# Stage order of the pipelined walk, the engine that builds the quad mask, and the DVE waits inside the layer-norm statistics

A Trainium2 kernel in raw Bass, reviewed for correctness before it was run.

## The reference

~~~python
import numpy as np
import jax
import jax.numpy as jnp
def _softmax(x, axis=-1):
    return jax.nn.softmax(x, axis=axis)
def _gelu(x):
    return jax.nn.gelu(x, approximate=True)
def _silu(x):
    return jax.nn.silu(x)
def _sigmoid(x):
    return jax.nn.sigmoid(x)
def _layernorm(x, axis=-1, eps=1e-05):
    m = jnp.mean(x, axis=axis, keepdims=True)
    v = jnp.var(x, axis=axis, keepdims=True)
    return (x - m) / jnp.sqrt(v + eps)
def _scatter_add(tgt, idx, src, axis=0):
    return tgt.at[idx].add(src)
def _segment_sum(src, seg, n):
    return jax.ops.segment_sum(src, seg, n)
kernel_name = 'mk_hybrid_d1_jaxref_r8_c6b708'
def setup_inputs(seed: int=0):
    np.random.seed(seed)
    _w = jnp.asarray
    def _L0_attn_a_setup():
        import jax, jax.numpy as jnp
        import numpy as np
        EMBED = 128
        HEADS = 16
        HEAD_DIM = EMBED // HEADS
        WIN = 32
        key = jax.random.key(seed)
        k0, k1, k2 = jax.random.split(key, 3)
        s = 0.02
        return {'x': jax.random.normal(k0, (4, 512, EMBED), dtype=jnp.float32), 'W_qkv': jax.random.normal(k1, (EMBED, 3 * EMBED), dtype=jnp.float32) * s, 'b_qkv': jnp.zeros((3 * EMBED,), dtype=jnp.float32), 'W_out': jax.random.normal(k2, (EMBED, EMBED), dtype=jnp.float32) * s, 'b_out': jnp.zeros((EMBED,), dtype=jnp.float32)}
    _L0_attn_a_in = _L0_attn_a_setup()
    def _L0_attn_b_setup():
        import jax, jax.numpy as jnp
        import numpy as np
        D_MODEL = 128
        NUM_HEADS = 16
        D_K = D_MODEL // NUM_HEADS
        key = jax.random.key(seed)
        k1, k2, k3, k4, k5 = jax.random.split(key, 5)
        scale = 1.0 / np.sqrt(D_MODEL)
        x = jax.random.normal(k1, (2, 1024, D_MODEL), dtype=jnp.float32)
        W_qkv = jax.random.normal(k2, (D_MODEL, 3 * D_MODEL), dtype=jnp.float32) * scale
        b_qkv = jax.random.normal(k3, (3 * D_MODEL,), dtype=jnp.float32) * 0.01
        W_out = jax.random.normal(k4, (D_MODEL, D_MODEL), dtype=jnp.float32) * scale
        b_out = jax.random.normal(k5, (D_MODEL,), dtype=jnp.float32) * 0.01
        return {'x': x, 'W_qkv': W_qkv, 'b_qkv': b_qkv, 'W_out': W_out, 'b_out': b_out}
    _L0_attn_b_in = _L0_attn_b_setup()
    def _L0_ffn_setup():
        import jax, jax.numpy as jnp
        import numpy as np
        N_EMBD = 128
        N_STATE = 512
        key = jax.random.key(seed)
        k_x, k_w1, k_b1, k_w2, k_b2 = jax.random.split(key, 5)
        x = jax.random.normal(k_x, (4, 256, N_EMBD), dtype=jnp.float32)
        w1 = jax.random.normal(k_w1, (N_EMBD, N_STATE), dtype=jnp.float32) * (1.0 / np.sqrt(N_EMBD))
        b1 = jax.random.normal(k_b1, (N_STATE,), dtype=jnp.float32) * 0.02
        w2 = jax.random.normal(k_w2, (N_STATE, N_EMBD), dtype=jnp.float32) * (1.0 / np.sqrt(N_STATE))
        b2 = jax.random.normal(k_b2, (N_EMBD,), dtype=jnp.float32) * 0.02
        return {'x': x, 'w1': w1, 'b1': b1, 'w2': w2, 'b2': b2}
    _L0_ffn_in = _L0_ffn_setup()
    _d = {'L0_attn_a_x': _L0_attn_a_in['x'], 'L0_attn_a_W_qkv': _L0_attn_a_in['W_qkv'], 'L0_attn_a_b_qkv': _L0_attn_a_in['b_qkv'], 'L0_attn_a_W_out': _L0_attn_a_in['W_out'], 'L0_attn_a_b_out': _L0_attn_a_in['b_out'], 'L0_attn_b_W_qkv': _L0_attn_b_in['W_qkv'], 'L0_attn_b_b_qkv': _L0_attn_b_in['b_qkv'], 'L0_attn_b_W_out': _L0_attn_b_in['W_out'], 'L0_attn_b_b_out': _L0_attn_b_in['b_out'], 'L0_ffn_w1': _L0_ffn_in['w1'], 'L0_ffn_b1': _L0_ffn_in['b1'], 'L0_ffn_w2': _L0_ffn_in['w2'], 'L0_ffn_b2': _L0_ffn_in['b2']}
    _x0 = _d['L0_attn_a_x']
    _d['L0_attn_a_x'] = jax.random.normal(jax.random.fold_in(jax.random.key(seed), 1), (2, 1024, 128), dtype=_x0.dtype)
    del _x0
    return _d
def reference(L0_attn_a_x, L0_attn_a_W_qkv, L0_attn_a_b_qkv, L0_attn_a_W_out, L0_attn_a_b_out, L0_attn_b_W_qkv, L0_attn_b_b_qkv, L0_attn_b_W_out, L0_attn_b_b_out, L0_ffn_w1, L0_ffn_b1, L0_ffn_w2, L0_ffn_b2):
    def _L0_attn_a_ref(x, W_qkv, b_qkv, W_out, b_out):
        import jax, jax.numpy as jnp
        import numpy as np
        EMBED = 128
        HEADS = 16
        HEAD_DIM = EMBED // HEADS
        WIN = 32
        B, L, C = x.shape
        pad_l = -L % WIN
        xp = jnp.pad(x, ((0, 0), (0, pad_l), (0, 0)))
        Lp = L + pad_l
        qkv = (xp @ W_qkv + b_qkv).reshape(B, Lp, 3, HEADS, HEAD_DIM)
        qkv = qkv.transpose(2, 0, 3, 1, 4)
        q, k, v = (qkv[0], qkv[1], qkv[2])
        step = WIN // 2
        Nw = (Lp - WIN) // step + 1
        win_idx = jnp.arange(Nw)[:, None] * step + jnp.arange(WIN)[None, :]
        def unfold(a):
            return a[:, :, win_idx, :].transpose(0, 1, 2, 4, 3)
        qw, kw, vw = (unfold(q), unfold(k), unfold(v))
        attn = jnp.einsum('bhndw,bhnew->bhnde', qw, kw) * HEAD_DIM ** (-0.5)
        attn = jax.nn.softmax(attn, axis=-1)
        o = jnp.einsum('bhnde,bhnew->bhndw', attn, vw)
        o = o.reshape(B, HEADS, -1, HEAD_DIM)
        o = o.transpose(0, 2, 1, 3).reshape(B, -1, C)
        o = o[:, :L]
        return o @ W_out + b_out
    def _L0_attn_b_ref(x, W_qkv, b_qkv, W_out, b_out):
        import jax, jax.numpy as jnp
        import numpy as np
        D_MODEL = 128
        NUM_HEADS = 16
        D_K = D_MODEL // NUM_HEADS
        B, S, _ = x.shape
        qkv = (jnp.einsum('bsd,de->bse', x, W_qkv) + b_qkv).reshape(B, S, NUM_HEADS, 3 * D_K)
        q, k, v = (qkv[..., :D_K], qkv[..., D_K:2 * D_K], qkv[..., 2 * D_K:])
        scores = jnp.einsum('bshd,bsgd->bshg', q, k) / np.sqrt(D_K)
        attn = jax.nn.softmax(scores, axis=-1)
        context = jnp.einsum('bshg,bsgd->bshd', attn, v).reshape(B, S, NUM_HEADS * D_K)
        return jnp.einsum('bsd,de->bse', context, W_out) + b_out
    def _L0_ffn_ref(x, w1, b1, w2, b2):
        import jax, jax.numpy as jnp
        import numpy as np
        N_EMBD = 128
        N_STATE = 512
        h = jax.nn.gelu(jnp.einsum('bse,eh->bsh', x, w1) + b1, approximate=False)
        return jnp.einsum('bsh,he->bse', h, w2) + b2
    x = L0_attn_a_x
    x = x + _L0_attn_a_ref(_layernorm(x, axis=-1), L0_attn_a_W_qkv, L0_attn_a_b_qkv, L0_attn_a_W_out, L0_attn_a_b_out)
    x = x + _L0_ffn_ref(_layernorm(x, axis=-1), L0_ffn_w1, L0_ffn_b1, L0_ffn_w2, L0_ffn_b2)
    x = x + _L0_attn_b_ref(_layernorm(x, axis=-1), L0_attn_b_W_qkv, L0_attn_b_b_qkv, L0_attn_b_W_out, L0_attn_b_b_out)
    x = x + _L0_ffn_ref(_layernorm(x, axis=-1), L0_ffn_w1, L0_ffn_b1, L0_ffn_w2, L0_ffn_b2)
    return x
_drawn_inputs = setup_inputs
def setup_inputs(seed=0):
    import zlib
    import numpy as np
    out = dict(_drawn_inputs(seed))
    spreads = {'L0_attn_a_b_qkv': (0.0, 0.8), 'L0_attn_a_b_out': (0.0, 0.1)}
    factors = {'L0_attn_a_W_qkv': 3.085,
     'L0_attn_a_W_out': 2.908,
     'L0_attn_b_b_qkv': 8.0,
     'L0_attn_b_b_out': 8.0,
     'L0_ffn_b1': 3.385}
    for name, (base, spread) in spreads.items():
        noise = np.random.default_rng([zlib.crc32(name.encode()), seed]).standard_normal(out[name].shape)
        drawn = base * np.exp(spread * noise) if base else spread * noise
        out[name] = jnp.asarray(drawn.astype(out[name].dtype))
    for name, factor in factors.items():
        out[name] = (out[name] * factor).astype(out[name].dtype)
    return out
~~~

## The kernel before

This version failed with a data race:

~~~text
RaceCondition: Serialization hazard (Pool instruction with Q7 core 0 reading SBUF partitions 32-47 then Pool instruction with Q7 core 2 reading SBUF partitions 32-47): the earlier instruction is Pool instruction #17 and engine Pool is only synchronized with Pool instructions through #15 when the current instruction issues; two Q7 cores both reading, or both writing, the same 16 SBUF partitions at the same time can corrupt data and hang the Pool engine (seen on trn2 hardware). Make the Pool engine wait for the earlier instruction's completion before it issues the current one.
Earlier instruction:
I-114 :  PL TensorCopy out=[dt.float32@quad_mask_set+1024:[[32, 32], [1, 32]]] in=[dt.float32@head_mask_set+4128:[[128, 32], [1, 32]]] 
Current instruction:
I-119 :  PL TensorTensor wait:S[ln_mv_a]>=1 out=[dt.float32@minus_a_set:[[2, 128], [1, 1]]] in=[dt.float32@mv_a_set:[[4, 128], [1, 1]], dt.float32@minus_one_set:[[1, 128], [1, 1]]] op=AluOpType.mult  update:S[ln_minus_a]++1
~~~

~~~python
from contextlib import ExitStack
import concourse.bass as bass
from concourse import mybir
P = 128
F32 = mybir.dt.float32
BF16 = mybir.dt.bfloat16
ALU = mybir.AluOpType
ACT = mybir.ActivationFunctionType
AX_X = mybir.AxisListType.X
HEADS = 16
HD = 8
WIN = 32
HOP = WIN // 2
EPS = 1e-5
SCALE = float(HD) ** -0.5
QUAD = 32
HQ = QUAD // HD
ROWS_PER_WIN = WIN
NW = P // ROWS_PER_WIN
GROUPS = WIN // HD
STEP = [("b_project", 6), ("b_scores_0", 5), ("b_residual", 6), ("b_scores_1", 5), ("b_softmax", 5),
        ("a_softmax", 1), ("a_front", 0), ("f2_up", 6), ("f1_up", 3), ("b_front", 4),
        ("b_context_0", 5), ("f2_down", 6), ("f1_down", 3), ("a_context", 2), ("b_context_1", 5),
        ("a_project", 2)]
LAG = max(d for _, d in STEP)
class Tile:
    def __init__(self, n, half):
        self.n, self.half = n, half
def wait(eng, sem, count):
    if isinstance(count, int) and count <= 0:
        return
    eng.wait_ge(sem, count)
def walk(eng, tiles, stages):
    def at(s):
        for name, lag in STEP:
            if name in stages and 0 <= s - lag < tiles:
                stages[name](Tile(s - lag, (s - lag) % 2))
    begin = LAG + 2
    for s in range(begin):
        at(s)
    with eng.Fori(0, (tiles - begin) // 2) as pair:
        for odd in range(2):
            for name, lag in STEP:
                if name in stages:
                    stages[name](Tile(pair * 2 + (begin + odd - lag), (begin + odd - lag) % 2))
    for s in range(begin + (tiles - begin) // 2 * 2, tiles + LAG):
        at(s)
def hybrid_block(nc, x, a_wqkv, a_bqkv, a_wout, a_bout, b_wqkv, b_bqkv, b_wout, b_bout,
                 f_w1, f_b1, f_w2, f_b2, out):
    B, L, C = x.shape
    FF = f_w1.shape[1]
    NF = FF // P
    TPB = L // P
    T = B * TPB
    assert C == P == HEADS * HD and NF * P == 512
    HOP_T = NW * HOP
    assert (L - P) // P * HOP_T + (NW - 1) * HOP + WIN <= L
    with ExitStack() as ctx:
        def sb(name, shape, dt=F32):
            return ctx.enter_context(nc.sbuf_tensor(name, shape, dt))
        def sem(name):
            return ctx.enter_context(nc.semaphore(name))
        xw = sb("xw", [P, T, C])
        xs = [sb(f"x{i}", [P, T, C]) for i in range(5)]
        wqkv_a, wout_a = sb("wqkv_a", [P, 3 * C]), sb("wout_a", [P, C])
        wqkv_b, wout_b = sb("wqkv_b", [P, 3 * C]), sb("wout_b", [P, C])
        w1, w2 = sb("w1", [P, FF]), sb("w2", [P, NF, C])
        BIAS = [("a_qkv", a_bqkv, 3 * C), ("a_out", a_bout, C), ("f1", f_b1, FF), ("f2", f_b2, C),
                ("b_qkv", b_bqkv, 3 * C), ("b_out", b_bout, C)]
        nb = sum(n for _, _, n in BIAS)
        bias32 = sb("bias32", [P, nb])
        bias_rest = sb("bias_rest", [P, nb])
        bias_part = sb("bias_part", [P, 3, nb], BF16)
        bias = sb("bias", [P, nb], BF16)
        at, bias_at = 0, {}
        for name, _, n in BIAS:
            bias_at[name] = slice(at, at + n)
            at += n
        ones = sb("ones", [P, P], BF16)
        minus_one, minus_half = sb("minus_one", [P, 1]), sb("minus_half", [P, 1])
        ident = sb("ident", [P, P])
        head_mask = sb("head_mask", [P, HEADS, HD])
        quad_mask = sb("quad_mask", [P, HQ, HD])
        LN = ("a", "f1", "b", "f2")
        sums = {k: sb(f"sums_{k}", [P, 2, 6]) for k in LN}
        mv = {k: sb(f"mv_{k}", [P, 2, 2]) for k in LN}
        spread = {k: sb(f"spread_{k}", [P, 2, 1]) for k in LN}
        minus = {k: sb(f"minus_{k}", [P, 2, 1]) for k in LN}
        rstd = {k: sb(f"rstd_{k}", [P, 2, 1]) for k in LN}
        shift = {k: sb(f"shift_{k}", [P, 2, 1]) for k in LN}
        xn = {k: sb(f"xn_{k}", [P, 2, C]) for k in LN}
        xnT = {k: sb(f"xnT_{k}", [P, 2, P]) for k in LN}
        q_a = sb("q_a", [P, 2, C])
        k_a = sb("k_a", [P, 2, NW, C])
        vT_a = sb("vT_a", [P, 2, P])
        gram = sb("gram", [P, 2, NW, HQ, HD])
        gram_own = sb("gram_own", [P, 2, NW, HQ, HD])
        logit = sb("logit", [P, NW, HD])
        logit_max = sb("logit_max", [P, NW])
        logit_low = sb("logit_low", [P, 2, NW, HD])
        e_a = sb("e_a", [P, 2, NW, HD])
        e_sum_a = sb("e_sum_a", [P, NW])
        e_inv_a = sb("e_inv_a", [P, 2, NW])
        e_diag = sb("e_diag", [P, 2, NW, HEADS, HD])
        eT = sb("eT", [P, 2, NW, P])
        o_a = sb("o_a", [P, 2, NW * GROUPS, HD])
        o_wide = sb("o_wide", [P, 2, NW * GROUPS, HQ, HD])
        o_turned = sb("o_turned", [P, 2, HQ, NW * GROUPS, HD])
        hT = {k: sb(f"hT_{k}", [P, 2, NF, P]) for k in ("f1", "f2")}
        qkv_b = sb("qkv_b", [P, 2, HEADS, 3, HD])
        HH = HEADS // 2
        qk = sb("qk", [P, 2, HH, HEADS, HD])
        pv = sb("pv", [P, 2, HH, HD, HEADS])
        s_b = sb("s_b", [P, HEADS, HEADS])
        s_max = sb("s_max", [P, HEADS])
        s_low = sb("s_low", [P, 2, HEADS, HEADS])
        p_b = sb("p_b", [P, 2, HEADS, HEADS])
        p_sum = sb("p_sum", [P, HEADS])
        p_inv = sb("p_inv", [P, HEADS])
        c_raw = sb("c_raw", [P, HEADS, HD])
        c_b = sb("c_b", [P, 2, HEADS, HD])
        cT_b = sb("cT_b", [P, 2, P])
        def bank(name):
            return ctx.enter_context(nc.psum_tensor(name, [P, 512], F32))
        ps_in, ps_gram, ps_eT, ps_out = bank("ps_in"), bank("ps_gram"), bank("ps_eT"), bank("ps_out")
        ps_f = {k: bank(f"ps_{k}") for k in ("f1", "f2")}
        ps_b = [bank("ps_b0"), bank("ps_b1")]
        n_early = 2
        xw_in = [sem("xw_first_in"), sem("xw_rest_in")]
        windows_loads = [16 * NW, 16 * NW * B]
        x_in = sem("x_in")
        w_in = {k: sem(f"w_{k}_in") for k in ("a_qkv", "a_out", "f", "b")}
        bias_in = sem("bias_in")
        bias_steps, bias_ready = sem("bias_steps"), sem("bias_ready")
        const_steps, scalars_ready = sem("const_steps"), sem("scalars_ready")
        ident_ready, masks_ready = sem("ident_ready"), sem("masks_ready")
        zeros_ready, ones_ready = sem("zeros_ready"), sem("ones_ready")
        ln_sums = {k: sem(f"ln_sums_{k}") for k in LN}
        ln_mv = {k: sem(f"ln_mv_{k}") for k in LN}
        ln_spread = {k: sem(f"ln_spread_{k}") for k in LN}
        ln_minus = {k: sem(f"ln_minus_{k}") for k in LN}
        ln_rstd = {k: sem(f"ln_rstd_{k}") for k in LN}
        ln_ready = {k: sem(f"ln_ready_{k}") for k in LN}
        xn_ready = {k: sem(f"xn_ready_{k}") for k in LN}
        xnT_psum = {k: sem(f"xnT_psum_{k}") for k in LN}
        xnT_ready = {k: sem(f"xnT_ready_{k}") for k in LN}
        x_ready = [x_in] + [sem(f"x{i}_ready") for i in range(1, 5)]
        qkv_psum_a, qk_ready_a, v_ready_a = sem("qkv_psum_a"), sem("qk_ready_a"), sem("v_ready_a")
        gram_psum, gram_ready, gram_own_ready = sem("gram_psum"), sem("gram_ready"), sem("gram_own_ready")
        logit_ready, logit_max_ready, logit_low_ready = (
            sem("logit_ready"), sem("logit_max_ready"), sem("logit_low_ready"))
        e_ready_a, e_sum_ready_a, e_inv_ready_a = sem("e_ready_a"), sem("e_sum_ready_a"), sem("e_inv_ready_a")
        e_diag_ready, eT_psum, eT_ready = sem("e_diag_ready"), sem("eT_psum"), sem("eT_ready")
        o_psum, o_ready, o_wide_ready, o_turned_ready = (
            sem("o_psum"), sem("o_ready"), sem("o_wide_ready"), sem("o_turned_ready"))
        y_psum = {k: sem(f"y_psum_{k}") for k in LN}
        h_psum = {k: sem(f"h_psum_{k}") for k in ("f1", "f2")}
        h_ready = {k: sem(f"h_ready_{k}") for k in ("f1", "f2")}
        qkv_psum_b, qkv_ready_b = sem("qkv_psum_b"), sem("qkv_ready_b")
        qk_ready_b = [sem("qk_ready_b0"), sem("qk_ready_b1")]
        s_ready = [sem("s_ready0"), sem("s_ready1")]
        s_max_ready, s_low_ready, p_ready = sem("s_max_ready"), sem("s_low_ready"), sem("p_ready")
        p_sum_ready, p_inv_ready = sem("p_sum_ready"), sem("p_inv_ready")
        pv_ready = [sem("pv_ready0"), sem("pv_ready1")]
        c_raw_ready = [sem("c_raw_ready0"), sem("c_raw_ready1")]
        c_ready, cT_psum, cT_ready = sem("c_ready"), sem("cT_psum"), sem("cT_ready")
        out_stored = sem("out_stored")
        LN_IN = {"a": None, "f1": 1, "b": 2, "f2": 3}
        FFN = {"f1": (1, 2), "f2": (3, 4)}
        x_rows = x.rearrange("b (i m j) c -> j m (b i) c", j=GROUPS, m=P // GROUPS)
        out_rows = out.rearrange("b (i m j) c -> (b i) j m c", j=GROUPS, m=P // GROUPS)
        block = ctx.enter_context(nc.Block())
        @block.sync
        def _(sp):
            def load_windows(first, last, done):
                for b in range(B):
                    lo, hi = max(first, b * TPB), min(last, (b + 1) * TPB)
                    if lo >= hi:
                        continue
                    for n in range(NW):
                        at = (lo - b * TPB) * HOP_T + n * HOP
                        src = x[b, at:at + WIN, :]
                        src = bass.AP(src.tensor, src.offset, [[C, WIN], [HOP_T * C, hi - lo], [1, C]])
                        sp.dma_start(xw[WIN * n:WIN * (n + 1), lo:hi, :], src).then_inc(done, 16)
            load_windows(0, n_early, xw_in[0])
            sp.dma_start(wqkv_a[:, :], a_wqkv).then_inc(w_in["a_qkv"], 16)
            load_windows(n_early, T, xw_in[1])
            sp.dma_start(wout_a[:, :], a_wout).then_inc(w_in["a_out"], 16)
            for j in range(GROUPS):
                sp.dma_start(xs[0][P // GROUPS * j:P // GROUPS * (j + 1), :, :], x_rows[j]).then_inc(x_in, 16)
            sp.dma_start(w1[:, :], f_w1).then_inc(w_in["f"], 16)
            sp.dma_start(w2[:, :, :], f_w2.rearrange("(k p) c -> p k c", p=P)).then_inc(w_in["f"], 16)
            sp.dma_start(wqkv_b[:, :], b_wqkv).then_inc(w_in["b"], 16)
            sp.dma_start(wout_b[:, :], b_wout).then_inc(w_in["b"], 16)
            def store(t):
                wait(sp, x_ready[4], t.n + 1)
                sp.dma_start(out_rows[t.n], xs[4][:, t.n, :]).then_inc(out_stored, 16)
            with sp.Fori(0, T) as t:
                store(Tile(t, None))
            sp.wait_ge(out_stored, 16 * T)
        @block.gpsimd
        def _(pool):
            nc.gpsimd.memset(ident[:, :], 0.0).then_inc(const_steps, 1)
            nc.gpsimd.memset(head_mask[:, :, :], 1.0).then_inc(const_steps, 1)
            nc.gpsimd.memset(k_a[:, :, :, :], 0.0).then_inc(zeros_ready, 1)
            nc.gpsimd.memset(bias[:, :], 0.0).then_inc(zeros_ready, 1)
            nc.gpsimd.memset(ones[:, :], 1.0).then_inc(ones_ready, 1)
            nc.gpsimd.memset(minus_one[:, :], -1.0).then_inc(scalars_ready, 1)
            nc.gpsimd.memset(minus_half[:, :], -0.5).then_inc(scalars_ready, 1)
            pool.wait_ge(const_steps, 2)
            nc.gpsimd.affine_select(out=ident[:, :], in_=ident[:, :], compare_op=ALU.not_equal, fill=1.0,
                                    base=0, pattern=[[-1, P]], channel_multiplier=1).then_inc(ident_ready, 1)
            nc.gpsimd.affine_select(out=head_mask[:, :, :], in_=head_mask[:, :, :], compare_op=ALU.is_ge,
                                    fill=0.0, base=0, pattern=[[-HD, HEADS], [0, HD]],
                                    channel_multiplier=1).then_inc(const_steps, 1)
            pool.wait_ge(const_steps, 3)
            nc.gpsimd.affine_select(out=head_mask[:, :, :], in_=head_mask[:, :, :], compare_op=ALU.is_ge,
                                    fill=0.0, base=HD - 1, pattern=[[HD, HEADS], [0, HD]],
                                    channel_multiplier=-1).then_inc(const_steps, 1)
            pool.wait_ge(const_steps, 4)
            for g in range(P // QUAD):
                last = nc.gpsimd.tensor_copy(quad_mask[QUAD * g:QUAD * (g + 1), :, :],
                                             head_mask[QUAD * g:QUAD * (g + 1), HQ * g:HQ * (g + 1), :])
            last.then_inc(masks_ready, 1)
            pool.wait_ge(scalars_ready, 2)
            def scales(k, t):
                h = t.half
                wait(pool, ln_mv[k], t.n + 1)
                wait(pool, xn_ready[k], t.n - 1)
                nc.gpsimd.tensor_tensor(minus[k][:, h, :], mv[k][:, h, 0:1], minus_one[:, :], ALU.mult
                                        ).then_inc(ln_minus[k], 1)
                wait(pool, ln_spread[k], t.n + 1)
                nc.gpsimd.tensor_tensor(rstd[k][:, h, :], spread[k][:, h, :], minus_half[:, :], ALU.pow
                                        ).then_inc(ln_rstd[k], 1)
                wait(pool, ln_minus[k], t.n + 1)
                wait(pool, ln_rstd[k], t.n + 1)
                nc.gpsimd.tensor_tensor(shift[k][:, h, :], minus[k][:, h, :], rstd[k][:, h, :], ALU.mult
                                        ).then_inc(ln_ready[k], 1)
            def front(k):
                return lambda t: scales(k, t)
            def a_softmax(t):
                wait(pool, gram_ready, t.n + 1)
                wait(pool, logit_ready, t.n - 1)
                nc.gpsimd.tensor_tensor(gram_own[:, t.half], gram[:, t.half],
                                        quad_mask[:, :, :].unsqueeze(1).broadcast_to([P, NW, HQ, HD]),
                                        ALU.mult).then_inc(gram_own_ready, 1)
                wait(pool, e_ready_a, t.n + 1)
                wait(pool, eT_psum, t.n - 1)
                nc.gpsimd.tensor_tensor(
                    e_diag[:, t.half],
                    e_a[:, t.half].unsqueeze(2).broadcast_to([P, NW, HEADS, HD]),
                    head_mask[:, :, :].unsqueeze(1).broadcast_to([P, NW, HEADS, HD]),
                    ALU.mult).then_inc(e_diag_ready, 1)
            def a_context(t):
                wait(pool, o_ready, t.n + 1)
                wait(pool, o_turned_ready, t.n - 1)
                nc.gpsimd.tensor_tensor(
                    o_wide[:, t.half],
                    o_a[:, t.half].unsqueeze(2).broadcast_to([P, NW * GROUPS, HQ, HD]),
                    quad_mask[:, :, :].unsqueeze(1).broadcast_to([P, NW * GROUPS, HQ, HD]),
                    ALU.mult).then_inc(o_wide_ready, 1)
            walk(pool, T, {"a_front": front("a"), "f1_up": front("f1"), "b_front": front("b"),
                           "f2_up": front("f2"), "a_softmax": a_softmax, "a_context": a_context})
        @block.scalar
        def _(act):
            at = 0
            for name, b, n in BIAS:
                act.dma_start(bias32[:, at:at + n], b.rearrange("(a n) -> a n", a=1).broadcast_to([P, n])
                              ).then_inc(bias_in, 16)
                at += n
            def normalise(k, t):
                src = xw if k == "a" else xs[LN_IN[k]]
                wait(act, ln_ready[k], t.n + 1)
                wait(act, xnT_psum[k], t.n - 1)
                nc.scalar.activation(xn[k][:, t.half, :], src[:, t.n, :], ACT.Identity,
                                     bias=shift[k][:, t.half, :], scale=rstd[k][:, t.half, :]
                                     ).then_inc(xn_ready[k], 1)
            def copy_xnT(k, t, psum, reader):
                wait(act, xnT_psum[k], t.n + 1)
                wait(act, reader, t.n - 1)
                nc.scalar.activation(xnT[k][:, t.half, :], psum, ACT.Copy).then_inc(xnT_ready[k], 1)
            def a_front(t):
                normalise("a", t)
                copy_xnT("a", t, ps_in[:, 3 * C:4 * C], qkv_psum_a)
                wait(act, qkv_psum_a, t.n + 1)
                wait(act, gram_psum, t.n - 1)
                if isinstance(t.n, int) and t.n == 0:
                    act.wait_ge(zeros_ready, 2)
                nc.scalar.activation(q_a[:, t.half, :], ps_in[:, 0:C], ACT.Copy)
                for n in range(NW):
                    rows = slice(WIN * n, WIN * (n + 1))
                    last = nc.scalar.activation(k_a[rows, t.half, n, :], ps_in[rows, C:2 * C], ACT.Copy)
                last.then_inc(qk_ready_a, 1)
                wait(act, o_psum, t.n - 1)
                nc.scalar.activation(vT_a[:, t.half, :], ps_in[:, 2 * C:3 * C], ACT.Copy
                                     ).then_inc(v_ready_a, 1)
                wait(act, gram_psum, t.n + 1)
                wait(act, gram_own_ready, t.n - 1)
                pg = ps_gram[:, :].rearrange("p (n c) -> p n c", n=NW)
                for g in range(P // QUAD):
                    rows = slice(QUAD * g, QUAD * (g + 1))
                    last = nc.scalar.activation(gram[rows, t.half].rearrange("p n h e -> p n (h e)"),
                                                pg[rows, :, rows], ACT.Copy)
                last.then_inc(gram_ready, 1)
            def a_softmax(t):
                wait(act, logit_low_ready, t.n + 1)
                wait(act, e_inv_ready_a, t.n - 1)
                wait(act, e_diag_ready, t.n - 1)
                nc.scalar.activation(e_a[:, t.half], logit_low[:, t.half], ACT.Exp, scale=SCALE
                                     ).then_inc(e_ready_a, 1)
                wait(act, eT_psum, t.n + 1)
                wait(act, o_psum, t.n - 1)
                nc.scalar.activation(eT[:, t.half].rearrange("p n c -> p (n c)"), ps_eT[:, :], ACT.Copy
                                     ).then_inc(eT_ready, 1)
            def up(k):
                def run(t):
                    normalise(k, t)
                    copy_xnT(k, t, ps_f[k][:, 0:P], h_psum[k])
                    wait(act, h_psum[k], t.n + 1)
                    wait(act, y_psum[k], t.n - 1)
                    nc.scalar.activation(hT[k][:, t.half].rearrange("p k c -> p (k c)"), ps_f[k][:, :],
                                         ACT.Gelu).then_inc(h_ready[k], 1)
                return run
            def b_front(t):
                ps = ps_b[t.half]
                normalise("b", t)
                copy_xnT("b", t, ps[:, 3 * C:4 * C], qkv_psum_b)
                wait(act, qkv_psum_b, t.n + 1)
                wait(act, c_ready, t.n - 1)
                nc.scalar.activation(qkv_b[:, t.half].rearrange("p h s d -> p (h s d)"), ps[:, 0:3 * C],
                                     ACT.Copy).then_inc(qkv_ready_b, 1)
            def b_softmax(t):
                wait(act, s_low_ready, t.n + 1)
                wait(act, c_raw_ready[1], t.n - 1)
                nc.scalar.activation(p_b[:, t.half], s_low[:, t.half], ACT.Exp, scale=SCALE
                                     ).then_inc(p_ready, 1)
            def b_project(t):
                wait(act, cT_psum, t.n + 1)
                wait(act, y_psum["b"], t.n - 1)
                nc.scalar.activation(cT_b[:, t.half, :], ps_b[t.half][:, 3 * C:4 * C], ACT.Copy
                                     ).then_inc(cT_ready, 1)
            walk(act, T, {"a_front": a_front, "a_softmax": a_softmax, "f1_up": up("f1"), "f2_up": up("f2"),
                          "b_front": b_front, "b_softmax": b_softmax, "b_project": b_project})
        @block.vector
        def _(dve):
            dve.wait_ge(bias_in, 16 * len(BIAS))
            dve.wait_ge(zeros_ready, 2)
            steps = 0
            src = bias32
            for k in range(3):
                nc.vector.tensor_copy(bias_part[:, k, :], src[:, :]).then_inc(bias_steps, 1)
                steps += 1
                dve.wait_ge(bias_steps, steps)
                row = slice(QUAD * k, QUAD * k + 1)
                last = nc.vector.tensor_copy(bias[row, :], bias_part[row, k, :])
                if k < 2:
                    nc.vector.tensor_tensor(bias_rest[:, :], src[:, :], bias_part[:, k, :],
                                            ALU.subtract).then_inc(bias_steps, 1)
                    steps += 1
                    dve.wait_ge(bias_steps, steps)
                    src = bias_rest
            last.then_inc(bias_ready, 1)
            def alone(eng):
                eng.wait_ge(zeros_ready, 1)
            def statistics(k, t):
                src = xw if k == "a" else xs[LN_IN[k]]
                if k != "a":
                    alone(dve)
                    wait(dve, x_ready[LN_IN[k]], t.n + 1)
                elif isinstance(t.n, int) and t.n in (0, n_early):
                    i = int(t.n > 0)
                    dve.wait_ge(xw_in[i], windows_loads[i])
                h = t.half
                done = t.n + 1 if isinstance(t.n, int) else dve.snap(t.n + 1)
                nc.vector.bn_stats(sums[k][:, h, :], src[:, t.n, :]).then_inc(ln_sums[k], 1)
                alone(dve)
                wait(dve, ln_sums[k], done)
                nc.vector.bn_aggr(mv[k][:, h, :], sums[k][:, h, :]).then_inc(ln_mv[k], 1)
                wait(dve, ln_mv[k], t.n + 1)
                wait(dve, ln_ready[k], t.n - 1)
                nc.vector.tensor_scalar_add(spread[k][:, h, :], mv[k][:, h, 1:2], EPS).then_inc(ln_spread[k], 1)
            def add_residual(k, t, src, dst, psum):
                wait(dve, y_psum[k], t.n + 1)
                if k == "a" and isinstance(t.n, int) and t.n == 0:
                    dve.wait_ge(x_in, 16 * GROUPS)
                nc.vector.tensor_tensor(xs[dst][:, t.n, :], psum, xs[src][:, t.n, :], ALU.add
                                        ).then_inc(x_ready[dst], 1)
            def a_front(t):
                statistics("a", t)
            def a_softmax(t):
                h = t.half
                wait(dve, gram_own_ready, t.n + 1)
                nc.vector.tensor_reduce(logit[:, :, :], gram_own[:, h].rearrange("p n h e -> p n e h"),
                                        AX_X, ALU.add).then_inc(logit_ready, 1)
                wait(dve, logit_ready, t.n + 1)
                nc.vector.tensor_reduce(logit_max[:, :], logit[:, :, :], AX_X, ALU.max
                                        ).then_inc(logit_max_ready, 1)
                wait(dve, logit_max_ready, t.n + 1)
                wait(dve, e_ready_a, t.n - 1)
                nc.vector.tensor_tensor(logit_low[:, h], logit[:, :, :],
                                        logit_max[:, :].unsqueeze(2).broadcast_to([P, NW, HD]),
                                        ALU.subtract).then_inc(logit_low_ready, 1)
                wait(dve, e_ready_a, t.n + 1)
                nc.vector.tensor_reduce(e_sum_a[:, :], e_a[:, h], AX_X, ALU.add).then_inc(e_sum_ready_a, 1)
                wait(dve, e_sum_ready_a, t.n + 1)
                nc.vector.reciprocal(e_inv_a[:, h, :], e_sum_a[:, :]).then_inc(e_inv_ready_a, 1)
            def a_context(t):
                wait(dve, o_psum, t.n + 1)
                wait(dve, e_inv_ready_a, t.n + 1)
                wait(dve, o_wide_ready, t.n - 1)
                nc.vector.tensor_tensor(
                    o_a[:, t.half].rearrange("p (j n) c -> p n j c", n=NW),
                    ps_out[:, 0:P].rearrange("p (n j c) -> p n j c", n=NW, j=GROUPS),
                    e_inv_a[:, t.half, :].unsqueeze(2).unsqueeze(3).broadcast_to([P, NW, GROUPS, HD]),
                    ALU.mult).then_inc(o_ready, 1)
            def a_project(t):
                wait(dve, o_wide_ready, t.n + 1)
                wait(dve, y_psum["a"], t.n - 1)
                nc.vector.transpose(o_turned[:, t.half].rearrange("p h m d -> p m h d"),
                                    o_wide[:, t.half]).then_inc(o_turned_ready, 1)
                add_residual("a", t, 0, 1, ps_out[:, C:2 * C])
            def up(k):
                return lambda t: statistics(k, t)
            def down(k):
                return lambda t: add_residual(k, t, *FFN[k], ps_f[k][:, 0:C])
            def b_scores(j):
                def run(t):
                    heads = slice(HH * j, HH * (j + 1))
                    q = qkv_b[:, t.half, heads, 0, :].unsqueeze(2).broadcast_to([P, HH, HEADS, HD])
                    k = ps_b[t.half][:, 0:3 * C].rearrange("p (h s d) -> p h s d", s=3, d=HD)[:, :, 1, :]
                    k = k.unsqueeze(1).broadcast_to([P, HH, HEADS, HD])
                    wait(dve, qkv_ready_b, t.n + 1)
                    nc.vector.tensor_tensor(qk[:, j], k, q, ALU.mult).then_inc(qk_ready_b[j], 1)
                    wait(dve, qk_ready_b[j], t.n + 1)
                    nc.vector.tensor_reduce(s_b[:, heads, :], qk[:, j], AX_X, ALU.add).then_inc(s_ready[j], 1)
                return run
            def b_softmax(t):
                h = t.half
                for j in range(2):
                    wait(dve, s_ready[j], t.n + 1)
                nc.vector.tensor_reduce(s_max[:, :], s_b[:, :, :], AX_X, ALU.max).then_inc(s_max_ready, 1)
                wait(dve, s_max_ready, t.n + 1)
                wait(dve, p_ready, t.n - 1)
                nc.vector.tensor_tensor(s_low[:, h], s_b[:, :, :],
                                        s_max[:, :].unsqueeze(2).broadcast_to([P, HEADS, HEADS]),
                                        ALU.subtract).then_inc(s_low_ready, 1)
            def b_context(j):
                def run(t):
                    h = t.half
                    heads = slice(HH * j, HH * (j + 1))
                    v = ps_b[h][:, 0:3 * C].rearrange("p (h s d) -> p d s h", s=3, d=HD)[:, :, 2, :]
                    v = v.unsqueeze(1).broadcast_to([P, HH, HD, HEADS])
                    p = p_b[:, h, heads, :].unsqueeze(2).broadcast_to([P, HH, HD, HEADS])
                    wait(dve, p_ready, t.n + 1)
                    nc.vector.tensor_tensor(pv[:, j], v, p, ALU.mult).then_inc(pv_ready[j], 1)
                    if j == 0:
                        nc.vector.tensor_reduce(p_sum[:, :], p_b[:, h], AX_X, ALU.add).then_inc(p_sum_ready, 1)
                    wait(dve, pv_ready[j], t.n + 1)
                    nc.vector.tensor_reduce(c_raw[:, heads, :], pv[:, j], AX_X, ALU.add
                                            ).then_inc(c_raw_ready[j], 1)
                    if j == 0:
                        wait(dve, p_sum_ready, t.n + 1)
                        nc.vector.reciprocal(p_inv[:, :], p_sum[:, :]).then_inc(p_inv_ready, 1)
                        return
                    wait(dve, p_inv_ready, t.n + 1)
                    for i in range(2):
                        wait(dve, c_raw_ready[i], t.n + 1)
                    wait(dve, cT_psum, t.n - 1)
                    nc.vector.tensor_tensor(c_b[:, h], c_raw[:, :, :],
                                            p_inv[:, :].unsqueeze(2).broadcast_to([P, HEADS, HD]),
                                            ALU.mult).then_inc(c_ready, 1)
                return run
            def b_residual(t):
                add_residual("b", t, 2, 3, ps_b[t.half][:, 0:C])
            def b_front(t):
                statistics("b", t)
            walk(dve, T, {"a_front": a_front, "a_softmax": a_softmax, "a_context": a_context,
                          "a_project": a_project, "f1_up": up("f1"), "f2_up": up("f2"),
                          "f1_down": down("f1"), "f2_down": down("f2"), "b_front": b_front,
                          "b_scores_0": b_scores(0), "b_scores_1": b_scores(1), "b_softmax": b_softmax,
                          "b_context_0": b_context(0), "b_context_1": b_context(1),
                          "b_residual": b_residual})
        @block.tensor
        def _(pe):
            pe.wait_ge(ident_ready, 1)
            pe.wait_ge(ones_ready, 1)
            def mm(psum, lhsT, rhs, start=False, stop=False):
                return nc.tensor.matmul(psum, lhsT, rhs, start=start, stop=stop)
            def turn(k, t, psum):
                wait(pe, xn_ready[k], t.n + 1)
                nc.tensor.transpose(psum, xn[k][:, t.half, :], ident[:, :]).then_inc(xnT_psum[k], 1)
            def first(t):
                return isinstance(t.n, int) and t.n == 0
            def a_front(t):
                wait(pe, v_ready_a, t.n)
                turn("a", t, ps_in[:, 3 * C:4 * C])
                wait(pe, xnT_ready["a"], t.n + 1)
                if first(t):
                    pe.wait_ge(w_in["a_qkv"], 16)
                    pe.wait_ge(bias_ready, 1)
                xT = xnT["a"][:, t.half, :]
                b = bias[:, bias_at["a_qkv"]]
                mm(ps_in[:, 0:2 * C], xT, wqkv_a[:, 0:2 * C], start=True)
                mm(ps_in[:, 0:2 * C], ones[:, :], b[:, 0:2 * C], stop=True)
                mm(ps_in[:, 2 * C:3 * C], wqkv_a[:, 2 * C:3 * C], xT, start=True)
                mm(ps_in[:, 2 * C:3 * C], b[:, 2 * C:3 * C], ones[:, :], stop=True).then_inc(qkv_psum_a, 1)
                wait(pe, qk_ready_a, t.n + 1)
                wait(pe, gram_ready, t.n)
                mm(ps_gram[:, :], q_a[:, t.half, :], k_a[:, t.half].rearrange("p n c -> p (n c)"),
                   start=True, stop=True).then_inc(gram_psum, 1)
            def a_softmax(t):
                wait(pe, e_diag_ready, t.n + 1)
                wait(pe, eT_ready, t.n)
                for n in range(NW):
                    last = nc.tensor.transpose(ps_eT[:, P * n:P * (n + 1)],
                                               e_diag[:, t.half, n].rearrange("p h e -> p (h e)"), ident[:, :])
                last.then_inc(eT_psum, 1)
            def a_context(t):
                wait(pe, eT_ready, t.n + 1)
                wait(pe, v_ready_a, t.n + 1)
                wait(pe, x_ready[1], t.n)
                for n in range(NW):
                    cols = slice(WIN * n, WIN * (n + 1))
                    last = mm(ps_out[:, cols], eT[:, t.half, n, :], vT_a[:, t.half, cols], start=True, stop=True)
                last.then_inc(o_psum, 1)
            def a_project(t):
                wait(pe, o_turned_ready, t.n + 1)
                wait(pe, o_ready, t.n + 1)
                if first(t):
                    pe.wait_ge(w_in["a_out"], 16)
                for i in range(HQ):
                    mm(ps_out[:, C:2 * C], o_turned[:, t.half, i].rearrange("p m d -> p (m d)"),
                       wout_a[:, :], start=i == 0)
                mm(ps_out[:, C:2 * C], ones[:, :], bias[:, bias_at["a_out"]], stop=True
                   ).then_inc(y_psum["a"], 1)
            def up(k):
                def run(t):
                    wait(pe, x_ready[FFN[k][1]], t.n)
                    turn(k, t, ps_f[k][:, 0:P])
                    if first(t):
                        pe.wait_ge(w_in["f"], 32)
                    wait(pe, xnT_ready[k], t.n + 1)
                    for i in range(NF):
                        cols = slice(P * i, P * (i + 1))
                        mm(ps_f[k][:, cols], w1[:, cols], xnT[k][:, t.half, :], start=True)
                        last = mm(ps_f[k][:, cols], bias[:, bias_at["f1"]][:, cols], ones[:, :], stop=True)
                    last.then_inc(h_psum[k], 1)
                return run
            def down(k):
                def run(t):
                    wait(pe, h_ready[k], t.n + 1)
                    for i in range(NF):
                        mm(ps_f[k][:, 0:C], hT[k][:, t.half, i, :], w2[:, i, :], start=i == 0)
                    mm(ps_f[k][:, 0:C], ones[:, :], bias[:, bias_at["f2"]], stop=True).then_inc(y_psum[k], 1)
                return run
            def b_front(t):
                ps = ps_b[t.half]
                wait(pe, x_ready[3], t.n - 1)
                turn("b", t, ps[:, 3 * C:4 * C])
                if first(t):
                    pe.wait_ge(w_in["b"], 32)
                wait(pe, xnT_ready["b"], t.n + 1)
                mm(ps[:, 0:3 * C], xnT["b"][:, t.half, :], wqkv_b[:, :], start=True)
                mm(ps[:, 0:3 * C], ones[:, :], bias[:, bias_at["b_qkv"]], stop=True).then_inc(qkv_psum_b, 1)
            def b_project(t):
                ps = ps_b[t.half]
                wait(pe, c_ready, t.n + 1)
                nc.tensor.transpose(ps[:, 3 * C:4 * C], c_b[:, t.half].rearrange("p h d -> p (h d)"),
                                    ident[:, :]).then_inc(cT_psum, 1)
                wait(pe, cT_ready, t.n + 1)
                mm(ps[:, 0:C], cT_b[:, t.half, :], wout_b[:, :], start=True)
                mm(ps[:, 0:C], ones[:, :], bias[:, bias_at["b_out"]], stop=True).then_inc(y_psum["b"], 1)
            walk(pe, T, {"a_front": a_front, "a_softmax": a_softmax, "a_context": a_context,
                         "a_project": a_project, "f1_up": up("f1"), "f2_up": up("f2"), "f1_down": down("f1"),
                         "f2_down": down("f2"), "b_front": b_front, "b_project": b_project})
_INS = ["L0_attn_a_x", "L0_attn_a_W_qkv", "L0_attn_a_b_qkv", "L0_attn_a_W_out", "L0_attn_a_b_out",
        "L0_attn_b_W_qkv", "L0_attn_b_b_qkv", "L0_attn_b_W_out", "L0_attn_b_b_out",
        "L0_ffn_w1", "L0_ffn_b1", "L0_ffn_w2", "L0_ffn_b2"]
def kernel(**inputs):
    import numpy as _np
    import concourse.bacc as _bacc
    from concourse import mybir as _mybir
    from concourse.bass_utils import run_bass_kernel_spmd as _run
    nc = _bacc.Bacc("TRN2", target_bir_lowering=False, num_devices=1)
    arrays, args = {}, []
    for name in _INS:
        a = _np.ascontiguousarray(inputs[name])
        arrays[f"in_{name}_dram"] = a
        args.append(nc.dram_tensor(f"in_{name}_dram", a.shape, _mybir.dt.from_np(a.dtype),
                                   kind="ExternalInput").ap())
    shape = inputs["L0_attn_a_x"].shape
    args.append(nc.dram_tensor("out_0_dram", shape, _mybir.dt.float32, kind="ExternalOutput").ap())
    hybrid_block(nc, *args)
    r = _run(nc, [arrays], core_ids=[0])
    return r.results[0]["out_0_dram"]
~~~

## The change

The version sets out to clear the Pool serialization hazard by building `quad_mask` with four ScalarE copies instead of four partial-partition Pool copies. Pool waits on `masks_ready` before it starts its walk. It also runs `a_context` ahead of `a_softmax` and `a_front` in each step, so that the attention output of tile s-2 is finished before ScalarE rewrites that half of `vT_a`. In the statistics, a one-column memset now carries the wait on `ln_sums`, replacing a dummy wait and a snapped register.

~~~diff
--- before.py
+++ after.py
@@ -18,11 +18,10 @@
 ROWS_PER_WIN = WIN
 NW = P // ROWS_PER_WIN
 GROUPS = WIN // HD
 STEP = [("b_project", 6), ("b_scores_0", 5), ("b_residual", 6), ("b_scores_1", 5), ("b_softmax", 5),
-        ("a_softmax", 1), ("a_front", 0), ("f2_up", 6), ("f1_up", 3), ("b_front", 4),
-        ("b_context_0", 5), ("f2_down", 6), ("f1_down", 3), ("a_context", 2), ("b_context_1", 5),
-        ("a_project", 2)]
+        ("a_context", 2), ("a_softmax", 1), ("a_front", 0), ("f2_up", 6), ("f1_up", 3), ("b_front", 4),
+        ("b_context_0", 5), ("f2_down", 6), ("f1_down", 3), ("a_project", 2), ("b_context_1", 5)]
 LAG = max(d for _, d in STEP)
 class Tile:
     def __init__(self, n, half):
         self.n, self.half = n, half
@@ -76,8 +75,9 @@
         for name, _, n in BIAS:
             bias_at[name] = slice(at, at + n)
             at += n
         ones = sb("ones", [P, P], BF16)
+        wait_carrier = sb("wait_carrier", [P, 1])
         minus_one, minus_half = sb("minus_one", [P, 1]), sb("minus_half", [P, 1])
         ident = sb("ident", [P, P])
         head_mask = sb("head_mask", [P, HEADS, HD])
         quad_mask = sb("quad_mask", [P, HQ, HD])
@@ -217,13 +217,10 @@
             nc.gpsimd.affine_select(out=head_mask[:, :, :], in_=head_mask[:, :, :], compare_op=ALU.is_ge,
                                     fill=0.0, base=HD - 1, pattern=[[HD, HEADS], [0, HD]],
                                     channel_multiplier=-1).then_inc(const_steps, 1)
             pool.wait_ge(const_steps, 4)
-            for g in range(P // QUAD):
-                last = nc.gpsimd.tensor_copy(quad_mask[QUAD * g:QUAD * (g + 1), :, :],
-                                             head_mask[QUAD * g:QUAD * (g + 1), HQ * g:HQ * (g + 1), :])
-            last.then_inc(masks_ready, 1)
             pool.wait_ge(scalars_ready, 2)
+            pool.wait_ge(masks_ready, 1)
             def scales(k, t):
                 h = t.half
                 wait(pool, ln_mv[k], t.n + 1)
                 wait(pool, xn_ready[k], t.n - 1)
@@ -267,8 +264,14 @@
             for name, b, n in BIAS:
                 act.dma_start(bias32[:, at:at + n], b.rearrange("(a n) -> a n", a=1).broadcast_to([P, n])
                               ).then_inc(bias_in, 16)
                 at += n
+            act.wait_ge(const_steps, 4)
+            for g in range(P // QUAD):
+                rows = slice(QUAD * g, QUAD * (g + 1))
+                last = nc.scalar.activation(quad_mask[rows, :, :], head_mask[rows, HQ * g:HQ * (g + 1), :],
+                                            ACT.Copy)
+            last.then_inc(masks_ready, 1)
             def normalise(k, t):
                 src = xw if k == "a" else xs[LN_IN[k]]
                 wait(act, ln_ready[k], t.n + 1)
                 wait(act, xnT_psum[k], t.n - 1)
@@ -370,12 +373,11 @@
                 elif isinstance(t.n, int) and t.n in (0, n_early):
                     i = int(t.n > 0)
                     dve.wait_ge(xw_in[i], windows_loads[i])
                 h = t.half
-                done = t.n + 1 if isinstance(t.n, int) else dve.snap(t.n + 1)
                 nc.vector.bn_stats(sums[k][:, h, :], src[:, t.n, :]).then_inc(ln_sums[k], 1)
-                alone(dve)
-                wait(dve, ln_sums[k], done)
+                wait(dve, ln_sums[k], t.n + 1)
+                nc.vector.memset(wait_carrier[:, :], 0.0)
                 nc.vector.bn_aggr(mv[k][:, h, :], sums[k][:, h, :]).then_inc(ln_mv[k], 1)
                 wait(dve, ln_mv[k], t.n + 1)
                 wait(dve, ln_ready[k], t.n - 1)
                 nc.vector.tensor_scalar_add(spread[k][:, h, :], mv[k][:, h, 1:2], EPS).then_inc(ln_spread[k], 1)
~~~

## The check

The check is the build for the chip, then a run in the instruction-level simulator with its race detector on. The run must end, and the outputs must be finite and agree with the reference within bounds. The ways it can end:

A. it passes
B. a data race: two accesses to the same memory (SBUF, PSUM or DRAM) that nothing orders, a PSUM bank conflict among them
C. a semaphore race: a wait that different increments can meet, or an increment or clear that is not ordered with a wait and can change what the wait sees
D. deadlock or hang: instructions wait on each other for ever, whether the build finds the cycle, the simulator stops, or the run times out
E. NaN or inf turns up in an output or on the way
F. wrong values: finite, but they differ from the reference by more than the check allows
G. a read of memory that was never written or still holds another tile's data, or an access out of bounds
H. the build refuses the kernel: no space, an operand or instruction that the hardware rules do not allow, or a check of the builder such as low-precision accumulation
I. the chip stops the program with an error

## The review, before the run

**Quad mask.** Pool makes four `const_steps` increments: two memsets and two `head_mask` selects. ScalarE waits `act.wait_ge(const_steps, 4)`, so `head_mask` is final when it is read. Four in-order copies write rows 0, 32, 64 and 96, and the last one increments `masks_ready`. Pool waits `pool.wait_ge(masks_ready, 1)` before any multiply by `quad_mask`. Pool reaches count 4 without needing ScalarE, so there is no cycle.

Every remaining Pool instruction spans all 128 partitions from partition 0. Each Q7 core therefore keeps to its own 16 partitions, and the reported hazard has no remaining source.

**Deadlock.** ScalarE's `a_front(s)` waits `o_psum >= s-1`, meaning `a_context(s-2)` has run on PE. In the old order PE reached `a_context` after `f1_up`. PE's `f1_up` needs ScalarE, which would still be inside `a_front`, so step 3 would have stuck. Now PE runs `a_context(s-2)` before `a_softmax` and `a_front`.

Its own inputs all come from earlier steps:
- `eT_ready` comes from step s-1 and `v_ready_a` from step s-2.
- `x_ready[1] >= n` comes from `a_project(n-1)` in step s-1.

The other waits point to an earlier step, an earlier stage, or the same stage in a consistent handoff. `b_front` needs `x_ready[3] >= n-1`, which `b_residual(s-6)` supplies earlier in the step. `a_project` on DVE waits on Pool's `a_context` and PE's last stage, and neither waits on anything DVE has left to do.

**Trip counts.** T=16, LAG=6 and `begin`=8. Eight static steps, four trips of two and six tail steps give every stage tiles 0..15 once. In the loop the smallest tile is 2, and halves match tile parity. The `first(t)` and `n_early` cases all fall in the static steps.

DMA counts agree: `xw_in` 64 and 128, `x_in` 64, `bias_in` 96, `w_in["f"]` and `w_in["b"]` 32, `out_stored` 256.

**Statistics.** `bn_stats` increments `ln_sums`. The memset of `wait_carrier` is held by `wait(dve, ln_sums[k], t.n + 1)`, and `bn_aggr` follows it on the in-order DVE queue, so `sums` is complete. `wait_carrier` is shared by four norms and has no reader. Each memset is followed by `bn_aggr` and `wait(dve, ln_mv[k], t.n + 1)`, which orders the next memset.

**`mv` reuse deserves the least trust.** `bn_aggr(n)` overwrites what Pool read for tile n-2, and `wait(dve, ln_ready[k], t.n - 1)` comes only afterwards. The order holds transitively:
- For `a`, `gram_own_ready >= n` comes from a Pool instruction after `scales` of tile n-1.
- For `f1` and `f2`, `y_psum[k] >= n` in the previous step's down stage depends on `xn` of tile n-1.
- For `b`, `qkv_ready_b >= n` in `b_scores_0` does the same.

These chains also hold in the tail steps.

**PSUM banks.** The eight tensors use eight banks.
- `ps_in` is rewritten after `v_ready_a >= n`.
- `ps_gram` is rewritten after `gram_ready >= n`, and `ps_eT` after `eT_ready >= n`.
- `ps_out` is rewritten after `x_ready[1] >= n`, and `y` is written only after `o_ready`.
- `ps_f` is rewritten after the residual of tile n-1.
- `ps_b[half]` passes from DVE to PE through `c_ready`, and the next `b_front` waits for the residual of tile n-2.

The Trainium skill's PSUM page says `first_mm` clears written bits over the bank. Each group closes before another starts in its bank, so no partial sum is lost.

**Double-buffered SBUF.** `vT_a`, `eT`, `e_diag`, `e_a`, `gram`, `gram_own`, `o_a`, `o_wide`, `o_turned`, `hT`, `p_b`, `c_b` and `cT_b` each wait for the tile n-2 reader. `e_inv_a` is safe in the new order, since `a_context(s-3)` ran a step earlier and DVE's `a_project(s-3)` then waited on `o_wide_ready`, which Pool raises only after its wait on `o_ready`.

**Layout and numerics.** Residual rows (j, n, d) match the `o_turned` columns. The mask values 0 and 1 copy exactly. Softmax subtracts the maximum, and the bias is split into three bf16 parts. The off-window rows of `k_a` are zeroed behind `zeros_ready`.

**Build.** The added tensor is one column. Partial-row ScalarE copies already exist for `k_a`. A memset carrying a register-valued wait is the only new form.

Chances: A 0.78, B 0.07, C 0.02, D 0.03, E 0.01, F 0.04, G 0.01, H 0.03, I 0.01.

Forecast: A

## The result

The version passed the check.

## Why

**The reported hazard.** The earlier run named a Pool copy in which core 0 read partitions 32-47, and a full-width Pool multiply in which core 2 read the same partitions. Pool was synchronized only through #15, and the copy was #17. In that version nothing waited on `masks_ready`.

Now the four copies are `nc.scalar.activation(quad_mask[rows, :, :], ...)`. Every remaining Pool instruction covers all 128 partitions, so the pairing of a narrow and a full-width Pool instruction is gone. The before and after runs decide this point.

**The mask data.** ScalarE waits `act.wait_ge(const_steps, 4)`. The four increments are two memsets and two `head_mask` selects, all on Pool. A wait for 3 would let ScalarE read `head_mask` while the second select still writes it.

On the reading side Pool has `pool.wait_ge(masks_ready, 1)`. Its first use of `quad_mask` also sits behind `gram_ready`, which ScalarE increments later in its own stream.

**The stage order.** Count step 3 in the old order. ScalarE has `a_front` of tile 3 before `f1_up` of tile 0. PE has `f1_up` of tile 0 before `a_context` of tile 1.

In `a_front`, ScalarE waits `wait(act, o_psum, t.n - 1)`, so it needs 2. The second increment belongs to PE's `a_context` of tile 1. PE would stop earlier, in `f1_up`, at `xn_ready["f1"] >= 1`, which ScalarE gives only after `a_front`. Each would hold what the other needs. This is not run, because the race was reported first.

In the new order PE reaches `a_context` of tile 1 before `a_softmax`, `a_front` and `f1_up`. Its waits are on `eT_ready` and `v_ready_a` at 2 and `x_ready[1]` at 1. All three are met by step 2.

**The statistics.** `bn_stats` increments `ln_sums`, the memset comes behind `wait(dve, ln_sums[k], t.n + 1)`, and `bn_aggr` follows the memset on the same queue. With no wait there, `bn_aggr` would read a result that the same engine had just written with nothing ordering the two. `wait_carrier` has no reader, and `wait(dve, ln_mv[k], t.n + 1)` comes before the next memset.

**Reuse of `mv`.** `bn_aggr` overwrites the half that Pool read two tiles before, and the `ln_ready` wait comes too late to guard it. The guard is indirect:
- For `a`, `gram_own_ready` in `a_softmax` follows Pool's scales of tile n-1.
- For `f1` and `f2`, the residual of tile n-1 depends on that tile's `xn`.
- For `b`, `qkv_ready_b` in `b_scores_0` does the same.

A reordering of `STEP` that put `a_front` before `a_softmax` would leave the first of these to the `gram_own_ready` wait of the step before.

**Not settled.** The three changes were run only together. No run shows whether the memset was needed in place of the dummy wait and the snapped register, or whether moving `a_project` ahead of `b_context_1` mattered. Keeping the copies on Pool and adding only the `masks_ready` wait is also not run.

## On a chip

The pass does not show that the ScalarE `Exp` and `Gelu` results on a chip stay within the check's bounds. The tool message says the Pool hazard was seen on trn2 hardware, but no chip run of either version is shown.

## The review in hindsight

The forecast was right. Two steps decided it. The first was the sentence that every remaining Pool instruction "spans all 128 partitions from partition 0", which closed the hazard for the whole Pool stream and not only for the reported pair. The second was the step-by-step trace of `o_psum` against the stage order, which gave the reordering a concrete reason and then tested the new order's own inputs.

It also found an indirect guard, the reuse of `mv`, and looked for the indirect chain for each norm instead of trusting the late `ln_ready` wait.

Its claim that the old order would have stuck at step 3 follows from the code; the only run of that order ended in the race report, so no run shows the stall.

## What to carry to other kernels

When Pool instructions cover different partition ranges, check which Q7 core serves each range and whether a wait lies between them; the race report shows that a narrow copy and a full-width multiply can meet on the same partitions through different cores. The Trainium skill's "GPSIMD Engine Reference" says consecutive Pool instructions are no barrier between the cores.

When the stage order of a software pipeline changes, recount every wait that reaches into another stage of the same step, and recheck buffers whose reuse is guarded only through a chain of other stages.
